# A change to a kernel

A Trainium2 kernel in raw Bass for eight cores. Each change is traced through the code before it is run; then its result is given, and at the end why.

## The inputs

From the reference program:

~~~python
kernel_name = 'mk_dlrm_tower_d1_rec_r8_b6b7fd'
~~~

The reference program's inputs, by name, type and shape, before any split over the cores:

~~~text
dense_ctx: float32 [1024, 16]
ids: int32 [1024, 32]
tbl_0: float32 [1250, 16]
tbl_1: float32 [1000, 16]
tbl_2: float32 [1250, 16]
tbl_3: float32 [12500, 16]
tbl_4: float32 [12500, 16]
tbl_5: float32 [1250, 16]
tbl_6: float32 [12500, 16]
tbl_7: float32 [125000, 16]
tbl_8: float32 [1000, 16]
tbl_9: float32 [12500, 16]
tbl_10: float32 [1000, 16]
tbl_11: float32 [1000, 16]
tbl_12: float32 [12500, 16]
tbl_13: float32 [12500, 16]
tbl_14: float32 [12500, 16]
tbl_15: float32 [1250, 16]
tbl_16: float32 [125000, 16]
tbl_17: float32 [125000, 16]
tbl_18: float32 [12500, 16]
tbl_19: float32 [125000, 16]
tbl_20: float32 [12500, 16]
tbl_21: float32 [1250, 16]
tbl_22: float32 [1250, 16]
tbl_23: float32 [1250, 16]
tbl_24: float32 [1000, 16]
tbl_25: float32 [12500, 16]
tbl_26: float32 [1250, 16]
tbl_27: float32 [12500, 16]
tbl_28: float32 [125000, 16]
tbl_29: float32 [125000, 16]
tbl_30: float32 [125000, 16]
tbl_31: float32 [1250, 16]
W_top1: float32 [272, 512]
b_top1: float32 [512]
W_top2: float32 [512, 256]
b_top2: float32 [256]
W_top3: float32 [256, 1]
L0_rec_W0: float32 [128, 1024]
L0_rec_b0: float32 [128]
L0_rec_W1: float32 [128, 2048]
L0_rec_b1: float32 [128]
L0_rec_W2: float32 [128, 2048]
L0_rec_b2: float32 [128]
~~~

## The kernel

This version passes the check below. Parts that the changes do not touch are left out, as marked.

~~~python
from contextlib import ExitStack
import concourse.bass as bass
from concourse import mybir
F32 = mybir.dt.float32
F32R = mybir.dt.float32r
I32 = mybir.dt.int32
ALU = mybir.AluOpType
ACT = mybir.ActivationFunctionType
AXIS = mybir.AxisListType
CORES = 8
FIELDS, EMB, P = 32, 16, 128
# ... lines 12 to 28 stand in the diff
INSIDE = {"1B": "0C", "1C": "0D", "1D": "0E"}
LAST = MAIN[-1]
# ... lines 31 to 84 stand in the diff
        def sb(name, shape, dt=F32):
            return ctx.enter_context(nc.sbuf_tensor(name, shape, dt))
        def ps(name, shape):
            return ctx.enter_context(nc.psum_tensor(name, shape, F32))
        def sem(name):
            return ctx.enter_context(nc.semaphore(name))
        NS, NN = len(SPLIT), len(NATIVE)
# ... lines 92 to 101 stand in the diff
        zlo = sb("zlo", [P, S_RING, 2 * WIDE], F32R)
        z16 = sb("z16", [96, WIDE])
        z16s = sb("z16s", [96, WIDE], F32R)
        w0 = sb("w0", [P, 4, P])
        w16 = sb("w16", [96, P])
        w16s = sb("w16s", [96, P], F32R)
        w_hi = sb("w_hi", [P, 2, 2 * NS, P], F32R)
        w_lo = sb("w_lo", [P, 2, 2 * NS, P], F32R)
        w_nat = sb("w_nat", [P, 2, 2 * NN, P])
        bias = sb("bias", [P, 3])
        kept = [sb(f"kept_{c}", [P, 2, WIDE]) for c in "ab"]
        zsum = sb("zsum", [P, 2, SAMPLES])
# ... lines 114 to 120 stand in the diff
        unused = xrep[1][:, :, :].rearrange("p t n -> p (t n)")
        warm = z_ring[:, Z_RING - 1, 0:P]
        w_stage = [unused[:, 0:stage].rearrange("p (t o) -> p t o", o=P),
                   xrep[0][:, 0:NS, WIDTH[0]:WIDTH[0] + 2 * P]]
# ... lines 125 to 163 stand in the diff
        top_in = sem("top_in")
        rows_made = sem("rows_made")
        rows_in = [sem(f"rows_in_{c}") for c in NAMES.lower()]
# ... lines 167 to 181 stand in the diff
        wlo_ready = sem("wlo_ready")
        z_ready = sem("z_ready")
# ... lines 184 to 186 left out
        pe_done = sem("pe_done")
# ... lines 188 to 196 left out
        a1_dve = sem("a1_dve")
        a2_act = sem("a2_act")
# ... lines 199 to 204 stand in the diff
            return z_ring[:, RING.index((step, i)) % Z_RING, 0:2 * WIDTH[chunk(step)]]
        def slot(step, i):
            return S_ITEMS.index((step, i)) % S_RING
        def hi_of(step, i):
            return zhi[:, slot(step, i), 0:2 * WIDTH[chunk(step)]]
        def lo_of(step, i):
            return zlo[:, slot(step, i), 0:2 * WIDTH[chunk(step)]]
        def before(items, item, n):
# ... lines 213 to 219 stand in the diff
        def low_slot_free(eng, step, i):
            old = before(S_ITEMS, (step, i), S_RING)
            if old:
                eng.wait_ge(pe_done, PE[old[0], f"L{old[1]}"])
        def as_staged(w, n):
            return w[:, n].rearrange("p (t k) o -> p t (k o)", k=2) if n else w[:, n]
        block = ctx.enter_context(nc.Block())
        @block.sync
        def _(sp):
# ... lines 229 to 312 stand in the diff
            sp.wait_ge(out_stored, 16)
        TOP_LOADS = 7
        @block.gpsimd
# ... lines 316 to 322 stand in the diff
                    ).then_inc(rows_in[q], 16)
            def low(step, i):
                pool.wait_ge(hi_ready, HI[step, i])
                low_slot_free(pool, step, i)
                nc.gpsimd.tensor_tensor(lo_of(step, i), z_pair_of(step, i),
                                        hi_of(step, i).bitcast(F32), ALU.subtract).then_inc(lo_pool_ready, 1)
            def sum_part(step):
                q, part = chunk(step), layer(step) - 1
# ... lines 331 to 333 left out
                width = WIDTH[q] // 2
                for n in range(3):
                    nc.gpsimd.tensor_tensor(v[:, 0:width], v[:, 0:width], v[:, width:2 * width],
# ... lines 337 to 343 stand in the diff
            GATHERS_AFTER = {"1A": (0, 8), "2A": (0, 0, 4)}
            SUM_AT = {"2A": "1A", "1B": "2A", "1C": "1B", "2B": "1C", "1D": "2B", "2C": "1D", "1E": "2C",
                      "2D": "1E", "2E": "2D"}
            pool.wait_ge(ids_in, 16)
            nc.gpsimd.tensor_tensor(
                rows[...], ids[:, 0, :], ids[:, 1, :], ALU.add).then_inc(rows_made, 1)
            pool.wait_ge(rows_made, 1)
# ... lines 351 to 357 stand in the diff
                        gathers += GATHERS_AFTER[step][k]
                    if i == RELU_AFTER and step in SUM_AT:
                        sum_part(SUM_AT[step])
            assert gathers == GATHERS
        @block.scalar
# ... lines 363 to 372 stand in the diff
                if old:
                    act.wait_ge(pe_done, PE[old[0], f"H{old[1]}"])
                    low_made(act, *old)
                copy(hi_of(step, i), z_pair_of(step, i)).then_inc(hi_ready, 1)
            def high16(step):
                act.wait_ge(z_ready, Z[step, "16"])
                if chunk(step):
                    act.wait_ge(pe_done, PE["0" + NAMES[chunk(step) - 1], "16"])
                w = WIDTH[chunk(step)]
                copy(z16s[:, 0:w], z16[:, 0:w]).then_inc(hi_ready, 1)
# ... lines 383 to 389 stand in the diff
                        act.wait_ge(sum_pool, SUM["2" + NAMES[c - 2]])
                    nc.scalar.activation(v[:, 1, :], yy[:, :], ACT.Relu,
                                         bias=bias[:, 2:3]).then_inc(y_read, 1)
                    return
                on, off = (up, down) if n == 0 else (down, up)
                to = h[c]
                if n == 0 and h_bank[c] in h_bank[:c]:
                    act.wait_ge(z_ready, Z["2" + NAMES[h_bank.index(h_bank[c])], Z_ORDER[-1]])
                nc.scalar.activation(to[on, :], yy[on, :], ACT.Relu, bias=bias[on, n:n + 1])
                nc.scalar.activation(to[off, :], yy[on, :], ACT.Relu,
                                     bias=bias[on, n:n + 1]).then_inc(h_ready, 1)
                if c >= 2 and n == 0:
# ... lines 402 to 443 stand in the diff
                nc.scalar.activation(a1[:, m, :], top1_bank[m][:, 0:SAMPLES], ACT.Relu,
                                     bias=tb1[:, m:m + 1]).then_inc(a1_act, 1)
            act.wait_ge(top2_done, 1)
            nc.scalar.activation(a2[:, 0, :], top2_bank[0][:, 0:SAMPLES], ACT.Relu,
                                 bias=tb2[:, 0:1]).then_inc(a2_act, 1)
        @block.vector
        def _(dve):
            def slot_free(step, i):
                old = before(RING, (step, i), Z_RING)
                if not old:
                    return
# ... lines 455 to 461 stand in the diff
            def z_pair(step, i):
                c, n = chunk(step), layer(step)
                if i == Z_ORDER[0]:
                    dve.wait_ge(h_ready, H[f"{n - 1}{step[1]}"])
                if n == 1:
                    dve.wait_ge(xrep_in[c % 2][i // 2], 32 * (c // 2 + 1))
                slot_free(step, i)
                nc.vector.tensor_tensor(
                    z_pair_of(step, i).rearrange("p (t n) -> p t n", t=2),
                    xrep[c % 2][:, 2 * i:2 * i + 2, 0:WIDTH[c]],
                    h[c][:, None, :].to_broadcast([P, 2, WIDTH[c]]), ALU.mult).then_inc(z_ready, 1)
            def low(step, i):
                dve.wait_ge(hi_ready, HI[step, i])
# ... lines 475 to 555 stand in the diff
            for m in (1, 3):
                dve.wait_ge(top1_done, m + 1)
                nc.vector.tensor_scalar(a1[:, m, :], top1_bank[m][:, 0:SAMPLES], tb1[:, m:m + 1], 0.0,
                                        ALU.add, ALU.max).then_inc(a1_dve, 1)
            dve.wait_ge(top2_done, 2)
            nc.vector.tensor_scalar(a2[:, 1, :], top2_bank[1][:, 0:SAMPLES], tb2[:, 1:2], 0.0,
                                    ALU.add, ALU.max).then_inc(a2_dve, 1)
            dve.wait_ge(top3_done, 1)
# ... lines 564 to 598 stand in the diff
                    pe.wait_ge(y_read, Y[old])
            def layer0(step):
                y_free(step)
                yy, width = y_of(step), WIDTH[chunk(step)]
                for i in range(2):
                    pe.wait_ge(z_ready, Z[step, i])
                    for k in range(2):
                        op = nc.tensor.matmul(yy, w0[:, 2 * i + k, :],
                                              z_pair_of(step, i)[:, k * width:(k + 1) * width],
                                              start=(i == 0 and k == 0), stop=False)
                    op.then_inc(pe_done, 1)
                pe.wait_ge(lo_dve_ready, LO_DVE[step, "16"])
                nc.tensor.matmul(yy, w16s[:, :], z16s[:, 0:width], start=False, stop=True).then_inc(pe_done, 1)
# ... lines 612 to 618 stand in the diff
                    terms = [(w_nat[:, n, 2 * at + k, :], z_pair_of(step, i), k) for k in range(2)]
                else:
                    at = SPLIT.index(i)
                    if kind == "H":
                        pe.wait_ge(hi_ready, HI[step, i])
# ... lines 624 to 628 left out
                for t, (w, z, k) in enumerate(terms):
                    op = nc.tensor.matmul(y_of(step), w, z[:, k * width:(k + 1) * width],
                                          start=(first and t == 0),
                                          stop=(final and t == len(terms) - 1))
# ... lines 633 to 655 stand in the diff
                if step == "2A":
                    pe.wait_ge(native_in[1], 16)
                    pe.wait_ge(wlo_ready, 3)
# ... lines 659 to 665 stand in the diff
                        if m == 3:
# ... lines 667 to 680 stand in the diff
                nc.tensor.matmul(top1_bank[m][:, 0:SAMPLES], t1[:, 1, m * P:(m + 1) * P], zsum[:, 1, :],
# ... lines 682 to 700 left out
def kernel(**inputs):
# ... lines 702 to 708 left out
    w0 = a["L0_rec_W0"].reshape(P, FIELDS, FIELDS)
# ... lines 710 to 716 left out
    low = np.arange(16)
# ... lines 718 to 724 left out
    first = np.array([sum(sizes[:f]) for f in range(FIELDS)], np.int32)
# ... lines 726 to 729 left out
    first = laid_out(np.broadcast_to(first, (SAMPLES, FIELDS)))
    ids = [np.stack([laid_out(v), first], axis=1) for v in a["ids"].reshape(CORES, SAMPLES, FIELDS)]
    part = np.arange(P)
    takes = [part, part + 16] + [part + part // FIELDS + 4 * j for j in range(4)]
    select = np.zeros((FIELDS, SLOTS, P), np.float32)
    select[np.stack(takes) % FIELDS, np.arange(SLOTS)[:, None], part[None, :]] = 1
    shared = {
        "table": np.concatenate([a[f"tbl_{f}"] for f in range(FIELDS)]),
        "eye": np.concatenate([np.tile(np.eye(CHUNK_S[0], dtype=np.float32), (GROUPS[0], 1)),
                               np.repeat(np.eye(GROUPS[0], dtype=np.float32), CHUNK_S[0], axis=0)], axis=1),
        "ident": np.eye(P, dtype=np.float32), "select": select,
        "w0": tiles(w0[:, rows, near]), "w0m": tiles(mirror),
# ... lines 742 to 762 left out
~~~

## The check

Each version is built for the chip and then run in the instruction-level simulator with its race detector on. The run must end, and the outputs must be finite and agree with the reference within bounds. A version can fail by a data race, a semaphore race, a deadlock, NaN or inf, wrong values, a read of memory that it has not written, or a refusal by the build. The simulator fills memory that was never written with NaN and refuses most reads of bytes that still belong to an earlier tile.

## Change 1, to the kernel above

~~~diff
--- before.py
+++ after.py
@@ -12,17 +12,19 @@
 HALF = P // 2
 BATCH = 1024
 SAMPLES = BATCH // CORES
-CHUNK_S = (16, 32, 32, 32, 16)
+CHUNK_S = (4,) * (SAMPLES // 4)
 CHUNKS = len(CHUNK_S)
 START = [sum(CHUNK_S[:c]) for c in range(CHUNKS)]
-WIDTH = [s * EMB for s in CHUNK_S]
-WIDE = max(WIDTH)
 GROUPS = [P // s for s in CHUNK_S]
 PER_GROUP = [FIELDS // g for g in GROUPS]
-GATHER_AT = [sum(PER_GROUP[:c]) for c in range(CHUNKS + 1)]
-GATHERS = GATHER_AT[-1]
+QUAD = CHUNK_S[0]
+GATHERS = CHUNKS
 NAMES = "ABCDE"
-COPIES = P // FIELDS
+SPAN = (16, 32, 32, 32, 16)
+BEGIN = [sum(SPAN[:c]) for c in range(len(SPAN))]
+WIDTH = [s * EMB for s in SPAN]
+WIDE = max(WIDTH)
+GATHER_AT = [b // QUAD for b in BEGIN] + [GATHERS]
 PAIRS = FIELDS // 4
 DENSE, TOP1, TOP2 = 16, 512, 256
 MAIN = ("0A", "1A", "0B", "2A", "1B", "1C", "2B", "1D", "2C", "1E", "2D", "2E")
@@ -31,54 +33,79 @@
 STEPS = tuple(s for m in MAIN for s in (m, INSIDE.get(m)) if s)
 RELU_ORDER = tuple(s for m in MAIN for s in (INSIDE.get(m), m) if s)
 Z_ORDER = (2, 0, 1, 3, 4, 5, 6, 7)
-CUT = {"1B": 3, "1C": 5, "1D": 5}
-class Share:
-    def __init__(self, dve, pe, pool):
-        self.dve, self.pe, self.pool = dve.split(), pe.split(), pool
-        self.dve_lows = tuple(int(x[1:]) for x in self.dve if x[0] == "d")
-        self.split = tuple(i for i in Z_ORDER if i in self.dve_lows + pool)
-        self.native = tuple(i for i in Z_ORDER if i not in self.split)
-    def lows_until(self, i):
-        return sum(x[0] == "d" for x in self.dve[:self.dve.index(f"z{i}") + 2])
-FIRST = Share("z2 z0 z1 z3 d1 z4 z5 z6 d5 z7 d6", "N2 H0 H1 H3 L1 N4 H5 H6 L0 N7 L5 L3 L6", (0, 3))
-FIVE = Share("z2 z0 z1 z3 d1 z4 z5 z6 z7 d6", "N2 H0 H1 H3 L1 N4 L0 H5 H6 L3 N7 L6 L5", (0, 3, 5))
-SIX = Share("z2 z0 z1 z3 d1 z4 z5 z6 z7 d6", "H2 H0 H1 H3 L2 L1 N4 L0 H5 H6 N7 L3 L6 L5", (2, 0, 3, 5))
-SEVEN = Share("z2 z0 z1 z3 d1 z4 z5 z6 d4 z7 d6", "H2 H0 H1 H3 L2 L1 H4 L0 H5 H6 L4 N7 L3 L6 L5",
-              (2, 0, 3, 5))
-SIX_POOL = Share("z2 z0 z1 z3 d1 z4 z5 z6 z7", "H2 H0 H1 H3 L2 L1 N4 L0 H5 H6 N7 L3 L5 L6", (2, 0, 3, 5, 6))
-SHARE = {"1A": FIRST, "2A": FIVE, "1B": SIX, "1C": SIX_POOL, "2B": SIX, "1D": SIX_POOL, "2C": SIX,
-         "1E": FIVE, "2D": SIX, "2E": SEVEN}
-SPLIT = tuple(i for i in range(PAIRS) if any(i in s.split for s in SHARE.values()))
-NATIVE = tuple(i for i in range(PAIRS) if any(i in s.native for s in SHARE.values()))
+DVE_ORDER = {
+    "0A": "sA xA aA qA bA lA w1 sB",
+    "1A": "z2 z0 xB z1 z3 d1 z4 qB z5 z6 aB d5 z7 bB sC d6",
+    "0B": "lB w2",
+    "2A": "z2 z0 xC z1 z3 d1 z4 z5 qC z6 z7 d6",
+    "1B": "z2 aC z0 z1 bC z3 d1 z4 lC z5 z6 sD z7 d6",
+    "1C": "z2 xD z0 z1 qD z3 d1 aD z4 z5 bD z6 lD z7",
+    "2B": "z2 z0 z1 z3 d1 z4 z5 z6 sE z7 d6",
+    "1D": "z2 xE z0 z1 qE z3 d1 aE z4 z5 bE z6 lE z7",
+    "2C": "z2 z0 z1 z3 d1 z4 z5 z6 z7 d6",
+    "1E": "z2 z0 z1 z3 d1 z4 z5 z6 z7 d6",
+    "2D": "z2 z0 z1 z3 d1 z4 z5 z6 z7 d6",
+    "2E": "z2 z0 z1 z3 d1 z4 z5 z6 d4 z7 d6",
+}
+PE_ORDER = {
+    "0A": "eA fA gA tA",
+    "1A": "N2 H0 H1 eB H3 L1 N4 H5 fB H6 L0 N7 gB L5 L3 L6",
+    "0B": "tB",
+    "2A": "N2 H0 H1 eC H3 L1 N4 L0 H5 H6 fC L3 N7 L6 L5",
+    "1B": "H2 H0 gC H1 H3 L2 L1 N4 tC L0 H5 H6 N7 L3 L6 L5",
+    "1C": "H2 H0 eD H1 H3 fD L2 L1 N4 gD L0 H5 H6 tD N7 L3 L5 L6",
+    "2B": "H2 H0 H1 H3 L2 L1 N4 L0 H5 H6 N7 L3 L6 L5",
+    "1D": "H2 H0 eE H1 H3 fE L2 L1 N4 gE L0 H5 H6 tE N7 L3 L5 L6",
+    "2C": "H2 H0 H1 H3 L2 L1 N4 L0 H5 H6 N7 L3 L6 L5",
+    "1E": "N2 H0 H1 H3 L1 N4 L0 H5 H6 L3 N7 L6 L5",
+    "2D": "H2 H0 H1 H3 L2 L1 N4 L0 H5 H6 N7 L3 L6 L5",
+    "2E": "H2 H0 H1 H3 L2 L1 H4 L0 H5 H6 L4 N7 L3 L6 L5",
+}
+ACT_ORDER = {
+    "0A": "xA cA w1 tA r0A xB",
+    "1A": "h0 h1 cB h3 h5 h6 w2",
+    "0B": "tB r1A",
+    "2A": "r0B xC h0 h1 cC h3 h5 h6",
+    "1B": "h2 h0 h1 tC h3 r2A h5 h6 r0C xD",
+    "1C": "h2 h0 cD h1 h3 r1B tD h5 h6 r0D",
+    "2B": "h2 h0 h1 h3 r1C h5 h6 xE",
+    "1D": "h2 h0 cE h1 h3 r2B tE h5 h6 r0E",
+    "2C": "h2 h0 h1 h3 r1D h5 h6",
+    "1E": "h0 h1 h3 r2C h5 h6",
+    "2D": "h2 h0 h1 h3 r1E h5 h6",
+    "2E": "h2 h0 h1 h3 r2D h4 h5 h6 r2E",
+}
+POOL_ORDER = {"1A": (0, 3), "2A": (0, 3, 5), "1B": (2, 0, 3, 5), "1C": (2, 0, 3, 5, 6), "2B": (2, 0, 3, 5),
+              "1D": (2, 0, 3, 5, 6), "2C": (2, 0, 3, 5), "1E": (0, 3, 5), "2D": (2, 0, 3, 5), "2E": (2, 0, 3, 5)}
 RELU_AFTER = 3
 Z_RING, S_RING, Y_BANKS = 8, 5, 3
-WARM_GATHER, WARM_TURNED, WARM_SELECTED, WARM_FIRST, WARM_SECOND = 25, 4, 2, 6, 8
-TURN = {"0A": 1, "1A": 2, "2A": 3, "1C": 4}
-TURN_AFTER = {"1A": "L3", "2A": "H6", "1C": "H5"}
-X4, ROT16, ROT = 0, 1, 2
-SLOTS = 6
 def layer(step):
     return int(step[0])
 def chunk(step):
     return NAMES.index(step[1])
-def in_order(layer0, rest, cut):
-    items = []
-    for s in MAIN:
-        own = [(s, k) for k in (layer0 if layer(s) == 0 else rest(s))]
-        n = cut(s) if s in INSIDE else len(own)
-        items += own[:n] + [(INSIDE[s], k) for k in layer0 if s in INSIDE] + own[n:]
-    return items
-def tally(items):
-    return {item: n + 1 for n, item in enumerate(items)}
-RING = in_order((0, 1), lambda s: Z_ORDER, lambda s: Z_ORDER.index(CUT[s]) + 1)
-S_ITEMS = in_order((), lambda s: SHARE[s].split, lambda s: 0)
-Z = tally(in_order((0, "16", 1), lambda s: Z_ORDER, lambda s: Z_ORDER.index(CUT[s]) + 1))
-PE = tally(in_order((0, 1, "16"), lambda s: SHARE[s].pe, lambda s: SHARE[s].pe.index(f"H{CUT[s]}") + 1))
-HI = tally(in_order(("16",), lambda s: SHARE[s].split, lambda s: SHARE[s].split.index(CUT[s]) + 1))
-LO_DVE = tally(in_order(("16",), lambda s: SHARE[s].dve_lows, lambda s: SHARE[s].lows_until(CUT[s])))
-LO_POOL = tally(in_order((), lambda s: SHARE[s].pool, lambda s: 0))
+def pairs(order, kinds):
+    return [(s, int(word[1:])) if word[1:].isdigit() else ("0" + word[1:], kinds[word[0]])
+            for s in MAIN for word in order[s].split() if word[0] in kinds]
+def tally(named):
+    return {item: n + 1 for n, item in enumerate(named)}
+SPLIT_OF = {s: tuple(int(w[1:]) for w in ACT_ORDER[s].split() if w[0] == "h") for s in MAIN}
+NATIVE_OF = {s: tuple(i for i in Z_ORDER if i not in SPLIT_OF[s]) for s in MAIN if layer(s)}
+SPLIT = tuple(i for i in range(PAIRS) if any(i in SPLIT_OF[s] for s in MAIN))
+NATIVE = tuple(i for i in range(PAIRS) if any(i in NATIVE_OF[s] for s in MAIN if layer(s)))
+RING = pairs(DVE_ORDER, {"z": None, "a": 0, "b": 1})
+Z = tally(pairs(DVE_ORDER, {"z": None, "a": 0, "q": "16", "b": 1}))
+S_ITEMS = pairs(ACT_ORDER, {"h": None})
+HI = tally(pairs(ACT_ORDER, {"h": None, "t": "16"}))
+LO_DVE = tally(pairs(DVE_ORDER, {"d": None, "l": "16"}))
+LO_POOL = tally([(s, i) for s in MAIN if layer(s) for i in POOL_ORDER[s]])
+PE = tally([item for s in MAIN for word in PE_ORDER[s].split() if word[0] in "NHLt"
+            for item in ([("0" + word[1:], k) for k in (0, 1, "16")] if word[0] == "t" else [(s, word)])])
 H = tally([s for s in RELU_ORDER if layer(s) < 2])
 Y = tally(RELU_ORDER)
+WARM_GATHER, WARM_FIRST, WARM_SECOND = 40, 6, 8
+X4, ROT16, ROT = 0, 1, 2
+SLOTS = 6
+SELECTED = {"e": (X4, ROT16), "f": (ROT, ROT + 1), "g": (ROT + 2, ROT + 3)}
 def build(nc, ids_d, table_d, eye_d, ident_d, select_d, w0_d, w0m_d, w16_d, w16m_d, w_split_d, w_native_d, bias_d,
           dense_d, top_w1, top_b1, top_w2, top_b2, top_w3, out_d):
     with ExitStack() as ctx:
@@ -92,10 +119,12 @@
         ids = sb("ids", [P, 2, GATHERS], I32)
         rows = sb("rows", [P, GATHERS], I32)
         gathered = sb("gathered", [P, GATHERS, EMB])
-        eye = sb("eye", [P, CHUNK_S[0] + GROUPS[0]])
-        ident = sb("ident", [P, P])
-        xt = sb("xt", [P, CHUNKS, P])
-        x0 = sb("x0", [P, SLOTS, WIDE])
+        eye = sb("eye", [P, QUAD + FIELDS])
+        early = sb("early", [P, 2, WIDE])
+        rounded = sb("rounded", [P, 2 * WIDE + SLOTS * P], F32R)
+        t2 = sb("t2", [P, 4, TOP2])
+        td = sb("td", [DENSE, TOP1])
+        dense = sb("dense", [DENSE, SAMPLES])
         xrep = [sb(f"xrep_{c}", [P, FIELDS // 2, WIDE]) for c in "ab"]
         z_ring = sb("z_ring", [P, Z_RING, 2 * WIDE])
         zhi = sb("zhi", [P, S_RING, 2 * WIDE], F32R)
@@ -114,7 +143,7 @@
         t3 = sb("t3", [P, 2])
         tb1 = sb("tb1", [P, 4])
         tb2 = sb("tb2", [P, 2])
-        a1 = sb("a1", [P, 4, SAMPLES])
+        a1 = gathered[:, :, :].rearrange("p n e -> p (n e)").rearrange("p (k n) -> p k n", k=4)
         a2 = sb("a2", [P, 2, SAMPLES])
         y_out = sb("y_out", [1, SAMPLES])
         stage = 2 * NS * P
@@ -125,39 +154,37 @@
         w0m = unused[:, stage:stage + 4 * P].rearrange("p (j o) -> p j o", j=4)
         w16m = unused[0:96, stage + 4 * P:stage + 5 * P]
         n = stage + 5 * P
-        select_stage = unused[0:FIELDS, n:n + SLOTS * P].rearrange("p (s o) -> p s o", o=P)
-        n += SLOTS * P
-        x = unused[0:FIELDS, n:n + WIDTH[0]]
-        n += WIDTH[0]
-        spread = unused[:, n:n + EMB * FIELDS].rearrange("p (e f) -> p e f", f=FIELDS)
-        top = x0[:, :, :].rearrange("p s n -> p (s n)")
-        n1, n2 = 2 * TOP1, 2 * TOP1 + 4 * TOP2
-        t1 = top[:, 0:n1].rearrange("p (k n) -> p k n", k=2)
-        t2 = top[:, n1:n2].rearrange("p (k n) -> p k n", k=4)
-        td = top[0:DENSE, n2:n2 + TOP1]
-        dense = top[0:DENSE, n2 + TOP1:n2 + TOP1 + SAMPLES]
-        select = zhi[0:FIELDS, 0, 0:SLOTS * P].rearrange("p (s o) -> p s o", o=P)
-        x_hi, x_lo = zhi[0:FIELDS, 1, 0:WIDTH[0]], zlo[0:FIELDS, 1, 0:WIDTH[0]]
-        x_dram = [nc.dram_tensor(f"x_dram_{c}", [2 * FIELDS, WIDTH[c]], F32, kind="Internal").ap()
-                  for c in range(CHUNKS)]
+        select_stage = unused[:, n:n + SLOTS * P]
+        t1 = early[:, :, :]
+        x4, spread = early[:, 0, :], early[:, 1, :]
+        x_hi, x_lo = rounded[:, 0:WIDE], rounded[:, WIDE:2 * WIDE]
+        select = rounded[:, 2 * WIDE:2 * WIDE + SLOTS * P].rearrange("p (s o) -> p s o", o=P)
+        x_dram = [nc.dram_tensor(f"x_dram_{c}", [FIELDS, WIDTH[c]], F32, kind="Internal").ap()
+                  for c in range(len(SPAN))]
         y_all = ps("y", [P, Y_BANKS, WIDE])
         y = [y_all[:, n, :] for n in range(Y_BANKS)]
-        h_all = ps("h", [P, 4, WIDE])
+        h_all = ps("h", [P, 3, WIDE])
         h_bank = (0, 1, 2, 0, 1)
         h = [h_all[:, n, 0:w] for n, w in zip(h_bank, WIDTH)]
-        spare = h_all[:, 3, :]
-        turned = ps("turned", [P, WIDE])
-        selected_pair = [y_all[:, 1:3, 0:WIDTH[0]], h_all[:, 2:4, 0:WIDTH[0]]]
-        selected_slot = [bank[:, 0:WIDTH[0]] for bank in
-                         (h_all[:, 0, :], h_all[:, 1, :], y[1], y[2], h_all[:, 2, :], spare)]
+        picked = ps("picked", [P, 2, WIDE])
+        def bank_of(c, slot):
+            if c == 0:
+                bank = {X4: h_all[:, 1, :], ROT16: h_all[:, 2, :], ROT: picked[:, 0, :], ROT + 1: picked[:, 1, :],
+                        ROT + 2: y[1], ROT + 3: y[2]}[slot]
+            else:
+                bank = picked[:, slot % 2, :]
+            return bank[:, 0:WIDTH[c]]
+        def banks_of(c, i):
+            return (picked if c or i == 0 else y_all[:, 1:3, :])[:, :, 0:WIDTH[c]]
         def y_of(step):
             return y[STEPS.index(step) % Y_BANKS][:, 0:WIDTH[chunk(step)]]
-        top1_bank = [spare, turned[:, :], h[2], y_of("1E")]
+        top1_bank = [picked[:, 0, :], picked[:, 1, :], h[2], y_of("1E")]
         top2_bank = [h[4], h[3]]
         top3_bank = y_of("2D")
         ids_in = sem("ids_in")
         w0_in = sem("w0_in")
         w16_in = sem("w16_in")
+        select_in = sem("select_in")
         bias_in = sem("bias_in")
         split_in = [sem(f"split_in_{n}") for n in (1, 2)]
         native_in = [sem(f"native_in_{n}") for n in (1, 2)]
@@ -167,15 +194,11 @@
         warm_ready = sem("warm_ready")
         select_ready = sem("select_ready")
         spread_ready = sem("spread_ready")
-        turned_ready = sem("turned_ready")
-        x_ready = sem("x_ready")
         x_hi_ready = sem("x_hi_ready")
         x_lo_ready = sem("x_lo_ready")
         selected = sem("selected")
         x4_ready = sem("x4_ready")
-        xt_ready = sem("xt_ready")
         x_stored = sem("x_stored")
-        x0_in = sem("x0_in")
         xrep_in = [[sem(f"xrep_in_{c}{q}") for q in range(4)] for c in "ab"]
         w0_ready = sem("w0_ready")
         whi_ready = sem("whi_ready")
@@ -199,6 +222,8 @@
         a2_dve = sem("a2_dve")
         y_out_ready = sem("y_out_ready")
         out_stored = sem("out_stored")
+        def selection(c, slot):
+            return SLOTS * c + slot + 1
         SUMS = [(s, layer(s) - 1) for s in STEPS if layer(s) and s != LAST]
         SUM = {s: n + 1 for n, (s, _) in enumerate(SUMS)}
         def z_pair_of(step, i):
@@ -213,7 +238,7 @@
             at = items.index(item) - n
             return items[at] if at >= 0 else None
         def low_made(eng, step, i):
-            if i in SHARE[step].pool:
+            if i in POOL_ORDER[step]:
                 eng.wait_ge(lo_pool_ready, LO_POOL[step, i])
             else:
                 eng.wait_ge(lo_dve_ready, LO_DVE[step, i])
@@ -229,84 +254,53 @@
             sp.dma_start(ids[...], ids_d).then_inc(ids_in, 16)
             for to, src in ((eye[...], eye_d), (w0[...], w0_d), (w0m, w0m_d)):
                 sp.dma_start(to, src).then_inc(w0_in, 16)
-            for to, src in ((w16[...], w16_d), (w16m, w16m_d), (select_stage, select_d)):
+            sp.dma_start(select_stage, bass.AP(tensor=select_d.tensor, offset=0,
+                                               ap=[[SLOTS * P, FIELDS], [0, QUAD], [1, SLOTS * P]])
+                         ).then_inc(select_in, 16)
+            for to, src in ((w16[...], w16_d), (w16m, w16m_d)):
                 sp.dma_start(to, src).then_inc(w16_in, 16)
+            sp.wait_ge(rows_in[0], 16 * (GATHER_AT[1] - GATHER_AT[0]))
             sp.dma_start(w_stage[0], w_split_d[:, 0]).then_inc(split_in[0], 16)
-            for to, src in ((bias[...], bias_d), (ident[...], ident_d)):
-                sp.dma_start(to, src).then_inc(bias_in, 16)
-            sp.wait_ge(rows_in[0], 16 * PER_GROUP[0])
-            sp.dma_start(w_stage[1], w_split_d[:, 1].rearrange("p (t k) o -> p t (k o)", k=2)
-                         ).then_inc(split_in[1], 16)
-            def x_rows(q, row, steps):
-                return bass.AP(tensor=x_dram[q].tensor, offset=row * WIDTH[q],
-                               ap=[[step * WIDTH[q], n] for step, n in steps] + [[1, WIDTH[q]]])
+            sp.dma_start(bias[...], bias_d).then_inc(bias_in, 16)
             def replicate(q, n):
                 for j in range(2):
                     sp.dma_start(xrep[q % 2][HALF * j:HALF * (j + 1), 4 * n:4 * n + 4, 0:WIDTH[q]],
-                                 x_rows(q, 8 * n + j, [(0, HALF), (2, 4)])
+                                 bass.AP(tensor=x_dram[q].tensor, offset=(8 * n + j) * WIDTH[q],
+                                         ap=[[0, HALF], [2 * WIDTH[q], 4], [1, WIDTH[q]]])
                                  ).then_inc(xrep_in[q % 2][n], 16)
-            def fetch_first():
-                sp.wait_ge(x_ready, 1)
-                sp.dma_start(x_dram[0][0:FIELDS, :], x).then_inc(x_stored, 16)
-                sp.dma_start(w_nat[:, 0], w_native_d[:, 0]).then_inc(native_in[0], 16)
-                sp.wait_ge(x_stored, 16)
-                for n in (1, 0):
-                    replicate(0, n)
             def store(q):
-                sp.wait_ge(xt_ready, q)
-                for r in range(2):
-                    sp.dma_start(bass.AP(tensor=x_dram[q].tensor, offset=r * FIELDS * WIDTH[q],
-                                         ap=[[CHUNK_S[q], PER_GROUP[q] * EMB],
-                                             [PER_GROUP[q] * WIDTH[q], GROUPS[q]], [1, CHUNK_S[q]]]),
-                                 xt[0:PER_GROUP[q] * EMB, q, :].rearrange("p (j b) -> p j b", j=GROUPS[q])
-                                 ).then_inc(x_stored, 16)
-            def fetch_x0(q):
-                sp.wait_ge(z_ready, Z["0" + NAMES[q - 1], 1])
-                sp.wait_ge(x_stored, 16 + 32 * q)
-                for r in range(COPIES):
-                    part = slice(FIELDS * r, FIELDS * (r + 1))
-                    sp.dma_start(x0[part, X4:ROT, 0:WIDTH[q]], x_rows(q, 0, [(1, FIELDS), (16, 2)])
-                                 ).then_inc(x0_in, 16)
-                    sp.dma_start(x0[part, ROT:SLOTS, 0:WIDTH[q]], x_rows(q, r, [(1, FIELDS), (4, 4)])
-                                 ).then_inc(x0_in, 16)
+                sp.wait_ge(x4_ready, q + 1)
+                sp.dma_start(x_dram[q], x4[0:FIELDS, 0:WIDTH[q]]).then_inc(x_stored, 16)
             def fetch_xrep(q, quarters=(1, 0, 2, 3)):
+                sp.wait_ge(x_stored, 16 * (q + 1))
                 for n in quarters:
                     if q >= 2:
                         sp.wait_ge(z_ready, Z["2" + NAMES[q - 2], 2 * n + 1])
                     replicate(q, n)
-            fetch_first()
-            replicate(0, 2)
+            store(0)
+            sp.dma_start(w_nat[:, 0], w_native_d[:, 0]).then_inc(native_in[0], 16)
+            fetch_xrep(0)
+            sp.dma_start(w_stage[1], w_split_d[:, 1].rearrange("p (t k) o -> p t (k o)", k=2)
+                         ).then_inc(split_in[1], 16)
+            sp.dma_start(w_nat[:, 1], w_native_d[:, 1]).then_inc(native_in[1], 16)
             store(1)
-            replicate(0, 3)
-            fetch_x0(1)
-            sp.dma_start(w_nat[:, 1], w_native_d[:, 1]).then_inc(native_in[1], 16)
-            sp.wait_ge(turned_ready, 1)
-            sp.wait_ge(x_lo_ready, 1)
             sp.wait_ge(w0_ready, 2)
             sp.wait_ge(wlo_ready, 2)
             sp.wait_ge(select_ready, 1)
-            replicate(1, 1)
+            fetch_xrep(1)
             store(2)
-            replicate(1, 0)
-            fetch_x0(2)
-            for n in (2, 3):
-                replicate(1, n)
             sp.wait_ge(wlo_ready, 3)
-            store(3)
-            fetch_xrep(2, (1, 0, 2))
-            fetch_x0(3)
-            fetch_xrep(2, (3,))
-            store(4)
-            fetch_xrep(3, (1, 0))
-            fetch_x0(4)
-            fetch_xrep(3, (2, 3))
+            for q in range(2, len(SPAN)):
+                fetch_xrep(q)
+                if q + 1 < len(SPAN):
+                    store(q + 1)
             sp.wait_ge(z_ready, Z["0" + NAMES[-1], 1])
-            fetch_xrep(4)
+            sp.wait_ge(selected, selection(len(SPAN) - 1, SLOTS - 1))
             sp.dma_start(t1, top_w1[0:2 * P, :].rearrange("(k p) n -> p k n", p=P)
                          ).then_inc(top_in, 16)
-            sp.dma_start(td, top_w1[2 * P:2 * P + DENSE, :]).then_inc(top_in, 16)
-            sp.dma_start(t2, top_w2.rearrange("(k p) n -> p k n", p=P)).then_inc(top_in, 16)
-            for to, src in ((dense, dense_d), (t3[...], top_w3), (tb1[...], top_b1), (tb2[...], top_b2)):
+            sp.dma_start(td[...], top_w1[2 * P:2 * P + DENSE, :]).then_inc(top_in, 16)
+            sp.dma_start(t2[...], top_w2.rearrange("(k p) n -> p k n", p=P)).then_inc(top_in, 16)
+            for to, src in ((dense[...], dense_d), (t3[...], top_w3), (tb1[...], top_b1), (tb2[...], top_b2)):
                 sp.dma_start(to, src).then_inc(top_in, 16)
             sp.wait_ge(y_out_ready, 1)
             sp.dma_start(out_d.rearrange("n a -> a n"), y_out[...]).then_inc(out_stored, 16)
@@ -316,7 +310,7 @@
         def _(pool):
             def gather(first, last):
                 for n in range(first, last):
-                    q = max(c for c in range(CHUNKS) if GATHER_AT[c] <= n)
+                    q = max(c for c in range(len(SPAN)) if GATHER_AT[c] <= n)
                     nc.gpsimd.indirect_dma_start(
                         out=gathered[:, n, :], out_offset=None, in_=table_d,
                         in_offset=bass.IndirectOffsetOnAxis(ap=rows[:, n:n + 1], axis=0),
@@ -337,7 +331,7 @@
                                             ALU.add).then_inc(folded, 1)
                     pool.wait_ge(folded, n0 + n + 1)
                     width //= 2
-                nc.gpsimd.tensor_tensor(zsum[:, part, START[q]:START[q] + CHUNK_S[q]],
+                nc.gpsimd.tensor_tensor(zsum[:, part, BEGIN[q]:BEGIN[q] + SPAN[q]],
                                         v[:, 0:width], v[:, width:2 * width],
                                         ALU.add).then_inc(sum_pool, 1)
             GATHERS_FIRST = 20
@@ -351,7 +345,7 @@
             gather(0, GATHERS_FIRST)
             gathers = GATHERS_FIRST
             for step in MAIN:
-                for k, i in enumerate(SHARE[step].pool if layer(step) else ()):
+                for k, i in enumerate(POOL_ORDER[step] if layer(step) else ()):
                     low(step, i)
                     if step in GATHERS_AFTER:
                         gather(gathers, gathers + GATHERS_AFTER[step][k])
@@ -363,10 +357,21 @@
         def _(act):
             def copy(to, src):
                 return nc.scalar.activation(to, src, ACT.Copy)
-            def turn_out(q):
-                act.wait_ge(turned_ready, q + 1)
-                copy(xt[0:PER_GROUP[q] * EMB, q, :], turned[0:PER_GROUP[q] * EMB, 0:P]
-                     ).then_inc(xt_ready, 1)
+            def high_x(c):
+                w = WIDTH[c]
+                act.wait_ge(spread_ready, c + 1)
+                if c:
+                    act.wait_ge(selected, selection(c - 1, SLOTS - 1))
+                copy(x_hi[:, 0:w], spread[:, 0:w]).then_inc(x_hi_ready, 1)
+            def copy_x(c):
+                act.wait_ge(selected, selection(c, X4))
+                if c:
+                    act.wait_ge(z_ready, Z["0" + NAMES[c - 1], 1])
+                    act.wait_ge(x_stored, 16 * c)
+                copy(x4[:, 0:WIDTH[c]], bank_of(c, X4)).then_inc(x4_ready, 1)
+            def high_weights(n):
+                act.wait_ge(split_in[n], 16)
+                copy(as_staged(w_hi, n), w_stage[n]).then_inc(whi_ready, 1)
             def high(step, i):
                 act.wait_ge(z_ready, Z[step, i])
                 old = before(S_ITEMS, (step, i), S_RING)
@@ -383,7 +388,7 @@
             up, down = slice(HALF, P), slice(0, HALF)
             def relu(step):
                 n, c = layer(step), chunk(step)
-                act.wait_ge(pe_done, PE[step, SHARE[step].pe[-1] if n else "16"])
+                act.wait_ge(pe_done, PE[step, PE_ORDER[step].split()[-1] if n else "16"])
                 yy, v = y_of(step), kept[c % 2][:, :, 0:WIDTH[c]]
                 if n == 2:
                     if c >= 2:
@@ -402,42 +407,27 @@
                     act.wait_ge(sum_pool, SUM["1" + NAMES[c - 2]])
                 nc.scalar.activation(v[off, 0, :], yy[off, :], ACT.Relu,
                                      bias=bias[off, n:n + 1]).then_inc(y_read, 1)
-            act.wait_ge(w16_in, 48)
-            copy(select, select_stage).then_inc(select_ready, 1)
+            act.wait_ge(select_in, 16)
+            copy(rounded[:, 2 * WIDE:], select_stage).then_inc(select_ready, 1)
             act.wait_ge(w0_ready, 2)
             copy(w16s[...], w16[...]).then_inc(whi_ready, 1)
-            act.wait_ge(split_in[0], 16)
-            copy(as_staged(w_hi, 0), w_stage[0]).then_inc(whi_ready, 1)
-            act.wait_ge(turned_ready, 1)
-            copy(x, turned[0:FIELDS, 0:WIDTH[0]]).then_inc(x_ready, 1)
-            act.wait_ge(x_ready, 1)
-            copy(x_hi, x).then_inc(x_hi_ready, 1)
-            act.wait_ge(selected, X4 + 1)
-            copy(x0[:, X4, 0:WIDTH[0]], selected_slot[X4]).then_inc(x4_ready, 1)
-            act.wait_ge(bias_in, 32)
-            high16("0A")
-            act.wait_ge(split_in[1], 16)
-            copy(as_staged(w_hi, 1), w_stage[1]).then_inc(whi_ready, 1)
-            relu("0A")
-            turn_out(TURN["0A"])
-            for step, last in zip(MAIN[1:], MAIN):
-                if layer(step) == 0:
-                    if step in TURN:
-                        turn_out(TURN[step])
-                    high16(step)
-                    relu(last)
-                    continue
-                for i in SHARE[step].split:
-                    high(step, i)
-                    if i == RELU_AFTER and last != "0A":
-                        relu(last)
-                    if step in INSIDE and i == CUT[step]:
-                        high16(INSIDE[step])
-                if step in TURN:
-                    turn_out(TURN[step])
-                if step in INSIDE:
-                    relu(INSIDE[step])
-            relu(LAST)
+            for step in MAIN:
+                for word in ACT_ORDER[step].split():
+                    kind, of = word[0], word[1:]
+                    if kind == "h":
+                        high(step, int(of))
+                    elif kind == "r":
+                        if of == "0A":
+                            act.wait_ge(bias_in, 16)
+                        relu(of)
+                    elif kind == "x":
+                        high_x(NAMES.index(of))
+                    elif kind == "c":
+                        copy_x(NAMES.index(of))
+                    elif kind == "t":
+                        high16("0" + of)
+                    elif kind == "w":
+                        high_weights(int(of) - 1)
             act.wait_ge(top_in, 16 * TOP_LOADS)
             for m in (0, 2):
                 act.wait_ge(top1_done, m + 1)
@@ -455,7 +445,7 @@
                 s, n = old
                 if layer(s) == 0:
                     dve.wait_ge(pe_done, PE[s, n])
-                elif n in SHARE[s].native:
+                elif n in NATIVE_OF[s]:
                     dve.wait_ge(pe_done, PE[s, f"N{n}"])
                 else:
                     low_made(dve, s, n)
@@ -475,81 +465,83 @@
                 low_slot_free(dve, step, i)
                 nc.vector.tensor_tensor(lo_of(step, i), z_pair_of(step, i),
                                         hi_of(step, i).bitcast(F32), ALU.subtract).then_inc(lo_dve_ready, 1)
-            def layer0(step):
-                c = chunk(step)
+            def spread_x(c):
+                n = SPAN[c] // QUAD
+                dve.wait_ge(rows_in[c], 16 * n)
+                if c:
+                    dve.wait_ge(x_hi_ready, c)
+                nc.vector.tensor_tensor(
+                    spread[:, 0:WIDTH[c]].rearrange("p (e n b) -> p e n b", n=n, b=QUAD),
+                    gathered[:, GATHER_AT[c]:GATHER_AT[c + 1], :].rearrange("p n e -> p e n")[:, :, :, None]
+                    .to_broadcast([P, EMB, n, QUAD]),
+                    eye[:, None, None, 0:QUAD].to_broadcast([P, EMB, n, QUAD]), ALU.mult
+                ).then_inc(spread_ready, 1)
+            def low_x(c):
                 w = WIDTH[c]
-                x4 = x0[:, X4:X4 + 1, 0:w]
-                shifted16 = x0[0:96, ROT16, 0:w]
-                shifted = [x0[:, n:n + 2, 0:w] for n in (ROT, ROT + 2)]
+                dve.wait_ge(x_hi_ready, c + 1)
                 if c:
-                    dve.wait_ge(x0_in, 16 * 2 * COPIES * c)
-                else:
-                    shifted16, shifted = selected_slot[ROT16][0:96, :], selected_pair
-                    dve.wait_ge(x4_ready, 1)
-                def pair(i):
-                    if c == 0:
-                        dve.wait_ge(selected, 3 * i + 3)
-                    slot_free(step, i)
-                    nc.vector.tensor_tensor(
-                        z_pair_of(step, i).rearrange("p (t n) -> p t n", t=2), shifted[i],
-                        x4.to_broadcast([P, 2, w]), ALU.mult).then_inc(z_ready, 1)
-                pair(0)
-                if c == 0:
-                    dve.wait_ge(selected, 4)
-                else:
+                    dve.wait_ge(selected, selection(c - 1, SLOTS - 1))
+                nc.vector.tensor_tensor(x_lo[:, 0:w], spread[:, 0:w], x_hi[:, 0:w].bitcast(F32),
+                                        ALU.subtract).then_inc(x_lo_ready, 1)
+            def pair0(c, i):
+                step, w = "0" + NAMES[c], WIDTH[c]
+                dve.wait_ge(x4_ready, c + 1)
+                dve.wait_ge(selected, selection(c, ROT + 2 * i + 1))
+                slot_free(step, i)
+                nc.vector.tensor_tensor(
+                    z_pair_of(step, i).rearrange("p (t n) -> p t n", t=2), banks_of(c, i),
+                    x4[:, None, 0:w].to_broadcast([P, 2, w]), ALU.mult).then_inc(z_ready, 1)
+            def short0(c):
+                w = WIDTH[c]
+                dve.wait_ge(x4_ready, c + 1)
+                dve.wait_ge(selected, selection(c, ROT16))
+                if c:
                     dve.wait_ge(lo_dve_ready, LO_DVE["0" + NAMES[c - 1], "16"])
-                nc.vector.tensor_tensor(z16[:, 0:w], shifted16, x0[0:96, X4, 0:w], ALU.mult
+                nc.vector.tensor_tensor(z16[:, 0:w], bank_of(c, ROT16)[0:96, :], x4[0:96, 0:w], ALU.mult
                                         ).then_inc(z_ready, 1)
-                pair(1)
             def low16(step):
                 dve.wait_ge(hi_ready, HI[step, "16"])
                 mid, w = slice(FIELDS, HALF), WIDTH[chunk(step)]
                 nc.vector.tensor_tensor(z16s[mid, 0:w], z16[mid, 0:w], z16s[mid, 0:w].bitcast(F32),
                                         ALU.subtract).then_inc(lo_dve_ready, 1)
             def w_low(n):
+                dve.wait_ge(whi_ready, n + 2)
                 nc.vector.tensor_tensor(as_staged(w_lo, n), w_stage[n], as_staged(w_hi, n).bitcast(F32),
                                         ALU.subtract).then_inc(wlo_ready, 1)
             nc.vector.memset(warm, 0.0).then_inc(warm_ready, 1)
             dve.wait_ge(w0_in, 3 * 16)
             nc.vector.tensor_tensor(w0[...], w0[...], w0m, ALU.add).then_inc(w0_ready, 1)
-            dve.wait_ge(w16_in, 3 * 16)
+            dve.wait_ge(w16_in, 2 * 16)
             nc.vector.tensor_tensor(w16[...], w16[...], w16m, ALU.add).then_inc(w0_ready, 1)
             dve.wait_ge(whi_ready, 1)
             dve.wait_ge(w0_ready, 2)
             third = slice(HALF, 96)
             nc.vector.tensor_tensor(w16s[third, :], w16[third, :], w16s[third, :].bitcast(F32),
                                     ALU.subtract).then_inc(wlo_ready, 1)
-            dve.wait_ge(rows_in[0], 16 * PER_GROUP[0])
-            j, k = GROUPS[0], PER_GROUP[0]
-            nc.vector.tensor_tensor(
-                spread.rearrange("p e (j k) -> p e j k", j=j),
-                gathered[:, 0:k, :].rearrange("p k e -> p e k")[:, :, None, :].to_broadcast([P, EMB, j, k]),
-                eye[:, None, CHUNK_S[0]:, None].to_broadcast([P, EMB, j, k]), ALU.mult
-            ).then_inc(spread_ready, 1)
-            dve.wait_ge(x_hi_ready, 1)
-            nc.vector.tensor_tensor(x_lo, x, x_hi.bitcast(F32), ALU.subtract).then_inc(x_lo_ready, 1)
-            layer0("0A")
-            low16("0A")
-            dve.wait_ge(whi_ready, 2)
-            w_low(0)
-            for step in MAIN[1:]:
-                if layer(step) == 0:
-                    if step == "0B":
-                        dve.wait_ge(whi_ready, 3)
-                        w_low(1)
-                    layer0(step)
-                    low16(step)
-                    continue
-                for item, earlier in zip(SHARE[step].dve, (None,) + tuple(SHARE[step].dve)):
-                    (z_pair if item[0] == "z" else low)(step, int(item[1:]))
-                    if step in INSIDE:
-                        if item == f"z{CUT[step]}":
-                            layer0(INSIDE[step])
-                        if earlier == f"z{CUT[step]}":
-                            low16(INSIDE[step])
+            for step in MAIN:
+                for word in DVE_ORDER[step].split():
+                    kind, of = word[0], word[1:]
+                    if kind == "z":
+                        z_pair(step, int(of))
+                    elif kind == "d":
+                        low(step, int(of))
+                    elif kind == "s":
+                        spread_x(NAMES.index(of))
+                    elif kind == "x":
+                        low_x(NAMES.index(of))
+                    elif kind == "a":
+                        pair0(NAMES.index(of), 0)
+                    elif kind == "q":
+                        short0(NAMES.index(of))
+                    elif kind == "b":
+                        pair0(NAMES.index(of), 1)
+                    elif kind == "l":
+                        low16("0" + of)
+                    elif kind == "w":
+                        w_low(int(of) - 1)
             dve.wait_ge(y_read, Y[LAST])
-            q = CHUNKS - 1
-            nc.vector.tensor_reduce(zsum[:, 1, START[q]:START[q] + CHUNK_S[q]],
+            q = len(SPAN) - 1
+            nc.vector.tensor_reduce(zsum[:, 1, BEGIN[q]:BEGIN[q] + SPAN[q]],
                                     kept[q % 2][:, 1, 0:WIDTH[q]].rearrange("p (e b) -> p b e", e=EMB),
                                     AXIS.X, ALU.add).then_inc(sum_dve, 1)
             dve.wait_ge(top_in, 16 * TOP_LOADS)
@@ -564,35 +556,25 @@
             nc.vector.tensor_copy(y_out[...], top3_bank[0:1, 0:SAMPLES]).then_inc(y_out_ready, 1)
         @block.tensor
         def _(pe):
-            def turn_first():
-                pe.wait_ge(spread_ready, 1)
-                for e in range(EMB):
-                    op = nc.tensor.matmul(turned[0:FIELDS, e * CHUNK_S[0]:(e + 1) * CHUNK_S[0]],
-                                          spread[:, e, :], eye[:, 0:CHUNK_S[0]], start=True, stop=True)
-                op.then_inc(turned_ready, 1)
-            def select_x():
-                pe.wait_ge(x_hi_ready, 1)
-                for slots in (X4, ROT, ROT + 1), (ROT16, ROT + 2, ROT + 3):
-                    for n in slots:
-                        nc.tensor.matmul(selected_slot[n], select[:, n, :], x_hi,
-                                         start=True, stop=False)
-                    pe.wait_ge(x_lo_ready, 1)
-                    for n in slots:
-                        nc.tensor.matmul(selected_slot[n], select[:, n, :], x_lo,
-                                         start=False, stop=True).then_inc(selected, 1)
+            def select_x(c, kind):
+                w = WIDTH[c]
+                pe.wait_ge(x_hi_ready, c + 1)
+                if c and kind == "e":
+                    pe.wait_ge(z_ready, Z["0" + NAMES[c - 1], 1])
+                elif c and kind == "f":
+                    pe.wait_ge(x4_ready, c + 1)
+                    pe.wait_ge(z_ready, Z["0" + NAMES[c], "16"])
+                elif c:
+                    pe.wait_ge(z_ready, Z["0" + NAMES[c], 0])
+                for n in SELECTED[kind]:
+                    nc.tensor.matmul(bank_of(c, n), select[:, n, :], x_hi[:, 0:w], start=True, stop=False)
+                pe.wait_ge(x_lo_ready, c + 1)
+                for n in SELECTED[kind]:
+                    nc.tensor.matmul(bank_of(c, n), select[:, n, :], x_lo[:, 0:w], start=False, stop=True
+                                     ).then_inc(selected, 1)
             def keep_warm(n, bank=y[0], operand=warm):
                 for _ in range(n):
                     nc.tensor.matmul(bank[:, 0:P], operand, operand, start=True, stop=True)
-            def turn(q):
-                if q > 1:
-                    pe.wait_ge(xt_ready, q - 1)
-                else:
-                    pe.wait_ge(x_ready, 1)
-                pe.wait_ge(rows_in[q], 16 * PER_GROUP[q])
-                nc.tensor.matmul(turned[0:PER_GROUP[q] * EMB, 0:P],
-                                 gathered[:, GATHER_AT[q]:GATHER_AT[q + 1], :].rearrange("p k e -> p (k e)"),
-                                 ident[:, :], start=True, stop=True, is_transpose=True
-                                 ).then_inc(turned_ready, 1)
             def y_free(step):
                 old = before(STEPS, step, Y_BANKS)
                 if old:
@@ -612,7 +594,8 @@
             def item_of(step, item):
                 kind, i = item[0], int(item[1:])
                 n, width = layer(step) - 1, WIDTH[chunk(step)]
-                first, final = item == SHARE[step].pe[0], item == SHARE[step].pe[-1]
+                own = [x for x in PE_ORDER[step].split() if x[0] in "NHL"]
+                first, final = item == own[0], item == own[-1]
                 if kind == "N":
                     pe.wait_ge(z_ready, Z[step, i])
                     at = NATIVE.index(i)
@@ -633,23 +616,18 @@
                 op.then_inc(pe_done, 1)
             pe.wait_ge(warm_ready, 1)
             keep_warm(WARM_GATHER)
-            pe.wait_ge(w0_in, 3 * 16)
-            turn_first()
             pe.wait_ge(select_ready, 1)
-            keep_warm(WARM_TURNED)
-            select_x()
-            keep_warm(WARM_SELECTED)
+            for kind in "efg":
+                select_x(0, kind)
             pe.wait_ge(w0_ready, 2)
             pe.wait_ge(wlo_ready, 1)
             layer0("0A")
-            pe.wait_ge(bias_in, 32)
-            keep_warm(WARM_FIRST, y[1], ident[:, :])
-            turn(TURN["0A"])
+            keep_warm(WARM_FIRST, y[1], w0[:, 0, :])
             pe.wait_ge(native_in[0], 16)
             pe.wait_ge(wlo_ready, 2)
             for step in MAIN[1:]:
                 if layer(step) == 0:
-                    keep_warm(WARM_SECOND, y_of(step), ident[:, :])
+                    keep_warm(WARM_SECOND, y_of(step), w0[:, 0, :])
                     layer0(step)
                     continue
                 y_free(step)
@@ -659,7 +637,7 @@
                 if step == LAST:
                     pe.wait_ge(top_in, 16 * TOP_LOADS)
                     pe.wait_ge(sum_pool, SUM["1E"])
-                    pe.wait_ge(xt_ready, CHUNKS - 1)
+                    pe.wait_ge(z_ready, Z["0" + NAMES[-1], 1])
                     pe.wait_ge(z_ready, Z["2C", Z_ORDER[-1]])
                     for m in range(4):
                         out = slice(m * P, (m + 1) * P)
@@ -667,14 +645,15 @@
                             pe.wait_ge(y_read, Y["1E"])
                         nc.tensor.matmul(top1_bank[m][:, 0:SAMPLES], t1[:, 0, out], zsum[:, 0, :],
                                          start=True, stop=False)
-                        nc.tensor.matmul(top1_bank[m][:, 0:SAMPLES], td[:, out], dense,
+                        nc.tensor.matmul(top1_bank[m][:, 0:SAMPLES], td[:, out], dense[...],
                                          start=False, stop=False)
-                for item in SHARE[step].pe:
-                    item_of(step, item)
-                    if step in TURN and item == TURN_AFTER[step]:
-                        turn(TURN[step])
-                    if step in INSIDE and item == f"H{CUT[step]}":
-                        layer0(INSIDE[step])
+                for word in PE_ORDER[step].split():
+                    if word[0] in "efg":
+                        select_x(NAMES.index(word[1:]), word[0])
+                    elif word[0] == "t":
+                        layer0("0" + word[1:])
+                    else:
+                        item_of(step, word)
             pe.wait_ge(sum_pool, SUM["2D"])
             pe.wait_ge(sum_dve, 1)
             for m in range(4):
~~~

### Trace

1. Hunks in order.
 - Constants: `CHUNK_S` becomes 32 fours (gather layout); `SPAN`, `BEGIN`, `WIDTH` keep the compute chunks; `GATHER_AT` is rebuilt.
 - `Share` is replaced by the word tables `DVE_ORDER`, `PE_ORDER`, `ACT_ORDER`, `POOL_ORDER`; the tallies are rebuilt.
 - SBUF: `ident`, `xt`, `x0` go; `early`, `rounded`, `t2`, `td`, `dense` come; `a1` aliases `gathered`.
 - PSUM: `h_all` has 3 banks, `picked` has 2, `turned` goes.
 - Semaphores: `select_in` comes; `turned_ready`, `x_ready`, `xt_ready`, `x0_in` go.
 - SP: select load replicated four times, `store` from `x4`, new fetch order.
 - Pool: order and names only.
 - ACT: `high_x`, `copy_x`, `high_weights`.
 - DVE: `spread_x`, `low_x`, `pair0`, `short0`.
 - PE: `select_x(c, kind)`; transposes go.

2. Space. In bytes per partition: ids 256, rows 128, gathered 2048, eye 144, early 4096, rounded 7168, t2 4096, td 2048, dense 512 give 20496. xrep 65536 gives 86032; z_ring 32768 and zhi+zlo 40960 give 159760. z16, z16s 4096, w0 2048, w16, w16s 1024 give 166928. NS is 7 and NN is 3: w_hi+w_lo 28672 and w_nat 6144 give 201744. bias 12, kept 8192, zsum 1024, t3/tb1/tb2 32, a2 1024, y_out 512 give 212540. The Trainium skill's SBUF page leaves about 208 KiB = 212992. Rounding the few small tensors up to 32 adds about 100, so it fits narrowly. PSUM is 3+3+2 = 8 banks.

3. Values of x. `GROUPS` is 32 and `PER_GROUP` 1. `eye` columns 0:4 have a one at p%4, so partition p is field p//4, sample p%4. `spread` column e·SPAN+4n+b holds `gathered[p,n,e]` where b = p%4. `[[SLOTS * P, FIELDS], [0, QUAD], [1, SLOTS * P]]` puts select row f on partitions 4f..4f+3. The K=128 matmul thus sums one nonzero term per output. Slot X4 gives field p%32, so `x4[0:FIELDS]` is x itself for the store. The layout code is left out, but the host's `eye` line and the old `spread` use the same p = group·size+sample rule.

4. Is the select DMA legal with source [32,4,768] and destination [128,768]? Element counts match (98304) and destination order is the source order. The destination rows lie on partitions through dim 0. The printed lines do not show whether the builder demands equal shapes; this stays a residual doubt. The spread operands have three free dims, as the removed spread had. In `pair0` and `short0` only one input is PSUM.

5. Gather counts. `GATHER_AT` is 0,4,12,20,28,32. `spread_x` waits 16·4, 16·8, 16·8, 16·8, 16·4. Pool issues 20, then 8 after the second low of 1A, then 4 after the third of 2A: 32, so the assertion holds.

6. Does spread B overwrite bytes low_x(A) still reads? `x_hi_ready >= c` covers only ACT. But DVE ran bA first, which waited `selected` 6, and PE raised that after `x_lo_ready` 1. sC follows bB, sD follows bC, sE follows bD, so the chain holds each time. `x_hi` and `x_lo` reuse waits `selection(c-1, 5)` = 6c, after PE's last read.

7. Is `x4` safe? `copy_x(c)` waits `z_ready` of pair 1 of c-1 (last DVE reader, since order is a, q, b) and `x_stored` 16·c (DMA reader). The stores never overlap: `store(q+1)` follows `fetch_xrep(q)`, which waits 16·(q+1). For the late `t1` load into `early`, SP has waited `x_stored` 80, pair E1 and `selected` 30.

8. PSUM. For A, the slots lie in h1, h2, picked 0/1, y1, y2, all distinct. PE's `layer0("0A")` waits both pairs before y1 is warmed. For c>0, e waits the previous pair 1; f waits `x4_ready` and z16; g waits pair 0. While ACT reads picked 0, PE finishes picked 1, another bank. No two engines meet in one bank. `selected` counts run e 1,2; f 3,4; g 5,6, matching slot+1.

9. Staging under xrep. `select_stage` ends at 3200 of 8192 in `xrep[1]`; chunk 1's replicate waits `w0_ready` 2, `wlo_ready` 2, `select_ready` 1. `w_stage[1]` uses columns 256:512 of `xrep[0]`; chunk 2's replicate waits `wlo_ready` 3. Both close.

10. Deadlock in 1A? DVE `z2 z0 xB z1 z3 d1 z4 qB z5 z6 aB d5 z7 bB`; PE `N2 H0 H1 eB H3 L1 N4 H5 fB H6 L0 N7 gB`; ACT `h0 h1 cB`. qB needs eB, which needs H1, hence z1: earlier. aB needs fB after H5, hence z5: earlier. bB needs gB after N7, hence z7: earlier. Ring positions: z6 at 8 frees aA, aB at 9 frees bA, bB at 11 frees z0 through the pool low.

11. 2A, 1B and 1C. xC waits spread 3 and `selected` 12, both earlier. In 1B, bC needs gC after H0, and z0 is earlier; PE's tC needs lC, which needs ACT's tC after h1. z7 at ring position 29 frees aC by `pe_done` of tC, whose needs N4 and lC precede it. In 1C, bD (37) frees z7 of 1B; gD needs N4, hence z4, ahead of bD; lD needs tD after h3 and r1B; PE's tD needs H6, hence z6, before lD. cD waits `x_stored` 48 from `store(2)`, issued long before. 1D repeats this with chunk E; `store(4)` needs `x4_ready` 5 and follows `fetch_xrep(3)`, which needs `x_stored` 64 and 2B.

12. Tallies. The r words read 0A 1A 0B 2A 0C 1B 0D 1C 2B 0E 1D 2C 1E 2D 2E, exactly `RELU_ORDER`. `HI`, `LO_DVE`, `Z`, `PE` are built from the executed words; a t word gives the three increments of layer0. `w_low(n)` waits `whi_ready` n+2, matching w16s=1, w1=2, w2=3.

13. Tail. `TOP_LOADS` is 7 and seven loads are issued. `a1` on `gathered` is written only after `top1_done`, behind all spreads. `picked` as `top1_bank` waits pair E1. The PE wait on `bias_in` went with `ident`; ACT waits 16 before its first relu.

14. Weighing. The riskiest new access is `spread` reuse with no direct wait for DVE's own low read, closed by `selected` raised after `x_lo_ready`. Orders, banks and counts close. The narrow SBUF margin and the differing DMA shapes are the remaining doubts; the forecast is a pass.

Verdict before the run: it passes the check (chance of passing: 77 in 100).

### Result

The version passed the check.

## Why change 1 passed

A near version deadlocked:

~~~text
DeadlockException: Deadlock detected!
simulate(): machine quiescent with 37 timeline(s) still parked — deadlock:
  core 0 I-1203: parked on SemWait { wait: SyncWait { sync_type: semaphore, id: 119, ant_name: Some("x_hi_ready"), wait_mode: sem_ge_imm, wait_value: Some(1), wait_reg: None }, receive_overhead_ns: 29 }
  core 0 I-214: parked on SemWait { wait: SyncWait { sync_type: semaphore, id: 136, ant_name: Some("hi_ready"), wait_mode: sem_ge_imm, wait_value: Some(2), wait_reg: None }, receive_overhead_ns: 35 }
  core 0 I-438: parked on SemWait { wait: SyncWait { sync_type: semaphore, id: 132, ant_name: Some("w0_ready"), wait_mode: sem_ge_imm, wait_va
~~~

From that version to this one:

~~~diff
--- before.py
+++ after.py
@@ -67,8 +67,8 @@
     "0B": "tB r1A",
     "2A": "r0B xC h0 h1 cC h3 h5 h6",
-    "1B": "h2 h0 h1 h3 r2A h5 tC h6 r0C xD",
-    "1C": "h2 h0 cD h1 h3 r1B h5 h6 tD r0D",
+    "1B": "h2 h0 h1 tC h3 r2A h5 h6 r0C xD",
+    "1C": "h2 h0 cD h1 h3 r1B tD h5 h6 r0D",
     "2B": "h2 h0 h1 h3 r1C h5 h6 xE",
-    "1D": "h2 h0 cE h1 h3 r2B h5 h6 tE r0E",
+    "1D": "h2 h0 cE h1 h3 r2B tE h5 h6 r0E",
     "2C": "h2 h0 h1 h3 r1D h5 h6",
     "1E": "h0 h1 h3 r2C h5 h6",
@@ -512,5 +512,5 @@
             dve.wait_ge(w0_in, 3 * 16)
             nc.vector.tensor_tensor(w0[...], w0[...], w0m, ALU.add).then_inc(w0_ready, 1)
-            dve.wait_ge(w16_in, 3 * 16)
+            dve.wait_ge(w16_in, 2 * 16)
             nc.vector.tensor_tensor(w16[...], w16[...], w16m, ALU.add).then_inc(w0_ready, 1)
             dve.wait_ge(whi_ready, 1)
~~~

The easiest place to break was a count. Moving the select load to its own `select_in` leaves `w16_in` with two DMAs, `w16[...]` and `w16m`, which give 32. The line `dve.wait_ge(w16_in, 2 * 16)` asks for 32 and is met.

The near version asks for `3 * 16` = 48, which no instruction supplies. The vector queue stops before the second `w0_ready` increment, so `act.wait_ge(w0_ready, 2)` parks, likely the third line (its value is cut off). Without `spread_x` and the scalar queue, `x_hi_ready` stays below 1, likely parking PE. Pool's first low needs `HI` of 1A's pair 0, which is 2: the second line. The rule is the code's own semaphore arithmetic.

The order in 1B also matters. DVE runs `z4 lC z5`, and `lC` needs the scalar `tC`. In the near version `h5` precedes `tC` and needs z5, which is behind `lC`: a cycle (not run, since the first stop comes earlier). `h2 h0 h1 tC h3` breaks it. 1C and 1D differ only in slack: there z6 comes before `lD` and `lE`.

`x_lo` closes `spread` reuse through `selected`.

On a chip. No chip run of this version is shown, and a pass in the simulator leaves that open.

The trace in hindsight. The forecast was right. Step 11 decided the 1B order: it placed ACT's `tC` after h1, so `lC` does not wait on z5. One detail was false: step 7 gives the DVE order as a, q, b, which holds for chunk A alone; B to E run q, a, b. Pair 1 is last in both, so its conclusion about `x4` stands. Recounted: 212540 bytes, ring positions 8, 9, 11, 29 and 37, `selected` 6c, `x_stored` 48 and 80, the gather split, `w_hi`/`w_nat` sizes and the relu order.

One omission: the trace never counted `w16_in` (two loads, 32), the place where the near version stops. Step 3 partly rested on the left-out host layout, and step 4 on unseen builder behaviour. The pass settles both for the simulator, with the narrow SBUF total of step 2.

To carry over. When a DMA is moved from a shared semaphore to its own, recount that semaphore's increments against every wait on it. When per-engine orders are retyped as tables, check each cross-engine word against the in-order neighbours on both queues.
